# A change to a kernel

A Trainium2 kernel in raw Bass. Each change is traced through the code before it is run; then its result is given, and at the end why.

## The inputs

From the reference program:

~~~python
kernel_name = 'mk_sandwich_d1_jaxref_r8_4fcaf9'
~~~

The reference program's inputs, by name, type and shape:

~~~text
L0_attn_x: float32 [32, 256, 128]
L0_attn_in_proj_w: float32 [128, 512]
L0_attn_conv_w: float32 [256, 1, 3]
L0_attn_conv_b: float32 [256]
L0_attn_x_proj_w: float32 [256, 288]
L0_attn_dt_proj_w: float32 [256, 256]
L0_attn_dt_proj_b: float32 [256]
L0_attn_out_proj_w: float32 [256, 128]
L0_attn_A_log: float32 [256, 16]
L0_attn_D_param: float32 [256]
L0_ffn_gate_w: float32 [16, 128]
L0_ffn_Wg: float32 [16, 256, 128]
L0_ffn_Wu: float32 [16, 256, 128]
L0_ffn_Wd: float32 [16, 128, 256]
L0_ffn_Ws_g: float32 [256, 128]
L0_ffn_Ws_u: float32 [256, 128]
L0_ffn_Ws_d: float32 [128, 256]
~~~

## The kernel

This version passes the check below. Parts that the changes do not touch are left out, as marked.

~~~python
from contextlib import ExitStack
import numpy as np
import concourse.bass as bass
from concourse import mybir
F32 = mybir.dt.float32
BF16 = mybir.dt.bfloat16
ALU = mybir.AluOpType
ACT = mybir.ActivationFunctionType
AX = mybir.AxisListType
P = 128
EPS = 1e-5
LOG = "natural_log"
LOG_EXP = "natural_log_exp_and_others"
def build(nc, a, out):
    B, S, DM = a["x"].shape
    TOK = B * S
    TILES = TOK // P
    DI = a["w_z"].shape[1]
    H2 = DI // P
    NG = DI // 64
    NSP = 8
    PAIRS = B // 2
    N = 2 * S
    CH = N // P
    STEPS = H2 * 4
    ITEMS = 2 * STEPS
    SPI = 2
    x_v = a["x"].rearrange("b (c p) d -> p (b c) d", p=P)
    out_v = out.rearrange("b (c p) d -> p (b c) d", p=P)
    bc_rows = nc.dram_tensor("bc_rows", (2, 32, N), F32, kind="Internal").ap()
    with ExitStack() as top:
        def sb(name, shape, dt=F32, ctx=top):
            return ctx.enter_context(nc.sbuf_tensor(name, shape, dt))
        def sem(name, ctx=top):
            return ctx.enter_context(nc.semaphore(name))
        X = sb("X", [P, TILES, DM])
        ident = sb("ident", [P, P])
        stats = sb("stats", [P, TILES, 6])
        mv = sb("mv", [P, TILES, 2])
        lnv = sb("lnv", [P, TILES])
        rstd = sb("rstd", [P, TILES])
        eps = sb("eps", [P, 1])
        xhT = sb("xhT", [P, B, S + 2])
        O = xhT[:, :, 0:S].rearrange("p b (c d) -> p b c d", d=DM)
        x_back = [sem(f"x_back{i}") for i in range(2)]
        mamba(nc, a, X, xhT, O, ident, stats, mv, lnv, rstd, eps, x_v, bc_rows, x_back,
              dict(B=B, S=S, DM=DM, TILES=TILES, DI=DI, H2=H2, NG=NG, NSP=NSP, PAIRS=PAIRS, N=N,
                   CH=CH, STEPS=STEPS, ITEMS=ITEMS, SPI=SPI))
        experts(nc, a, X, O, xhT, ident, eps, out_v, x_back, dict(B=B, S=S, DM=DM, TILES=TILES))
def mamba(nc, a, X, xhT, O, ident, stats, mv, lnv, rstd, eps, x_v, bc_rows, x_back, k):
    B, S, DM, TILES, DI, H2, NG = (k[n] for n in ("B", "S", "DM", "TILES", "DI", "H2", "NG"))
# ... lines 52 to 58 stand in the diff
            return ctx.enter_context(nc.sbuf_tensor(name, shape, dt))
        def sem(name):
            return ctx.enter_context(nc.semaphore(name))
        w_z = sb("w_z", [P, DI])
        w_conv = sb("w_conv", [P, 3, DI])
        conv_b = sb("conv_b", [P, H2])
        w_delta = sb("w_delta", [P, 2, DI])
        w_bc = sb("w_bc", [P, 2, 32])
        dt_b = sb("dt_b", [P, H2])
        w_out = sb("w_out", [P, 2, DM])
        decay = sb("decay", [P, NG * NSP])
        dskip = sb("dskip", [P, H2])
        neg_ident = sb("neg_ident", [P, P])
        zeros = sb("zeros", [P, 2 * SPI, 1])
        skip_diag = sb("skip_diag", [P, H2, P])
        fold = sb("fold", [P, 64])
        uz = sb("uz", [P, 2, 4, N])
        dd = sb("dd", [P, 2, H2, N])
        delta, absx = dd[:, 0], dd[:, 1]
        relux = sb("relux", [P, H2, N])
        logx = sb("logx", [P, H2, N])
        dup = sb("dup", [P, 2, 2, H2, 2, N])
        bcf = sb("bcf", [32, N])
        b_dup = sb("b_dup", [P, 2, NSP, N])
        c_dup = X[:].rearrange("p (k t) d -> p k (t d)", k=2).rearrange("p k (s n) -> p k s n", s=NSP)
        states = sb("states", [P, RING, SPI, N])
        da = ctx.enter_context(nc.psum_tensor("da", [P, 3, SPI, N], F32))
        yp = ctx.enter_context(nc.psum_tensor("yp", [P, N], F32))
        mp = ctx.enter_context(nc.psum_tensor("mp", [P, N], F32))
        xh = dup[:, 1, 0].rearrange("p h g (c d) -> p (h g) c d", d=DM)
        w_xdT = dup[:, 1, 1, 0, 0, :].rearrange("p (k n) -> p k n", k=2)
        w_dt = dup[:, 1, 1, 0, 1, :].rearrange("p (k n) -> p k n", k=2)
        w_rest = dup[:, 1, 1, 1].rearrange("p g n -> p (g n)")
        w_u = w_rest[:, 0:DI]
# ... lines 93 to 95 left out
        QT, QP = TILES // 4, PAIRS // 4
# ... lines 97 to 102 left out
        id_zero = sem("id_zero")
        id_ready = sem("id_ready")
        pads_ready = sem("pads_ready")
        eps_ready = sem("eps_ready")
        exp_ready = sem("exp_ready")
        decay_ready = sem("decay_ready")
        wc_ready = sem("wc_ready")
        skip_ready = sem("skip_ready")
        wp_ready = sem("wp_ready")
        wd_ready = sem("wd_ready")
        stats_ready = sem("stats_ready")
        mv_ready = sem("mv_ready")
        ln_ready = sem("ln_ready")
        rstd_ready = sem("rstd_ready")
        xh_ready = sem("xh_ready")
        tp_ready = sem("tp_ready")
        tp_free = sem("tp_free")
        da_ready = sem("da_ready")
        dbu_ready = sem("dbu_ready")
        scan_done = sem("scan_done")
        hc_dve = sem("hc_dve")
        hc_pool = sem("hc_pool")
        sum_done = sem("sum_done")
        gate_done = sem("gate_done")
        mp_ready = sem("mp_ready")
        mp_free = sem("mp_free")
        silu_done = sem("silu_done")
        sp_exp = sem("sp_exp")
        sp_one = sem("sp_one")
        sp_log = sem("sp_log")
        sp_lost = sem("sp_lost")
        sp_sum = sem("sp_sum")
        zeros_set = sem("zeros_set")
        delta_ready = sem("delta_ready")
        du_ready = sem("du_ready")
        rows_out = [sem(f"rows_out{i}") for i in range(2)]
        b_in = [sem(f"b_in{i}") for i in range(2)]
# ... lines 140 to 146 stand in the diff
            if is_at(n, 0):
                return 9 + stage - (stage > OUT)
            if is_at(n, PAIRS - 1):
                return 8 * n + 6
            return 8 * n + 8 + stage
        def over_pairs(eng, body):
            body(0, 0, 0, True, False)
            with eng.Fori(0, (PAIRS - 4) // 2) as j:
                body(2 * j + 1, 1, j, False, False)
                body(2 * j + 2, 0, j + 1, False, False)
            for n in range(PAIRS - 3, PAIRS):
                body(n, n % 2, n // 2, False, n == PAIRS - 1)
        def item(i):
            return i // 8, SPI * (i % 8 // 2), i % 2
        ON_POOL = (1, 4, 7, 10, 13)
        POOL_C = len(ON_POOL)
        DVE_C = ITEMS - POOL_C
        BUFFER = (0, 1, 2, 0, 1, 2, 0, 2, 0, 2, 0, 1, 2, 0, 1, 2)
        SOFT, SOFT_FIRST, BEFORE_SOFT, AFTER_SOFT = 1, 2, 4, 11
        def on_pool(i):
            return i in ON_POOL
        def pool_c(n, i):
            return POOL_C * n + sum(j <= i for j in ON_POOL)
        def dve_c(n, i):
            return DVE_C * n + i + 1 - sum(j <= i for j in ON_POOL)
        def user_before(i):
            j = i - 1
            while BUFFER[j % ITEMS] != BUFFER[i]:
                j -= 1
            return j
        def soft(m):
            return da[:, SOFT_FIRST if is_at(m, 0) else SOFT]
# ... lines 179 to 185 stand in the diff
                if not (isinstance(no, int) and no == 0):
                    pe.wait_ge(mp_free, no)
                u = uz[:, 1 - par, 2:4, :]
                if stage in (CONV0, CONV1):
                    h = stage - CONV0
                    for tap in range(3):
                        last = nc.tensor.matmul(mp[:].rearrange("p (b t) -> p b t", b=2),
                                                w_conv[:, tap, h * P:(h + 1) * P],
                                                xhT[:, bass.ds(2 * m, 2), tap:tap + S], start=(tap == 0), stop=(tap == 2))
                elif stage in (Z0, Z1):
                    h = stage - Z0
                    last = nc.tensor.matmul(mp[:].rearrange("p (b t) -> p b t", b=2),
                                            w_z[:, h * P:(h + 1) * P],
                                            xhT[:, bass.ds(2 * m, 2), 1:S + 1], start=True, stop=True)
                elif stage in (DELTA0, DELTA1):
                    h = stage - DELTA0
                    pe.wait_ge(silu_done, m + 1)
                    for c in range(2):
                        last = nc.tensor.matmul(mp[:], w_delta[:, c, h * P:(h + 1) * P], u[:, c, :],
                                                start=(c == 0), stop=(c == 1))
                elif stage == BC:
                    for c in range(2):
                        last = nc.tensor.matmul(mp[0:32, :], w_bc[:, c, :], u[:, c, :], start=(c == 0), stop=(c == 1))
                last.then_inc(mp_ready, 1)
            def output(m, par, no):
                pe.wait_ge(mp_free, no)
                pe.wait_ge(gate_done, 2 * m + 2)
                for c in range(CH):
                    for h in range(H2):
                        last = nc.tensor.matmul(mp[:, c * DM:(c + 1) * DM], uz[:, par, h, c * P:(c + 1) * P],
                                                w_out[:, h, :], start=(h == 0), stop=(h == 1))
                last.then_inc(mp_ready, 1)
            def sums(m, par, step):
                h, q = step // 4, step % 4
                if q == 0:
                    if not (is_at(m, 0) and h == 0):
                        pe.wait_ge(gate_done, 2 * m + h)
                    nc.tensor.matmul(yp[:], skip_diag[:, h, :], uz[:, 1 - par, 2 + h, :], start=True, stop=False,
                                     skip_group_check=True)
                pe.wait_ge(hc_dve, dve_c(m, 2 * step + 1))
                if on_pool(2 * step) or on_pool(2 * step + 1):
                    pe.wait_ge(hc_pool, pool_c(m, 2 * step + 1))
                for s in range(SPI):
                    for i in range(2):
                        last = nc.tensor.matmul(yp[64 * i:64 * i + 64, :], fold[:], states[:, (2 * step + i) % RING, s, :],
                                                start=False, stop=(q == 3 and s == SPI - 1), skip_group_check=True)
                last.then_inc(sum_done, 1)
            def softplus(m):
                pe.wait_ge(sp_lost, m + 1)
                for h in range(H2):
                    nc.tensor.matmul(soft(m)[:, h, :], neg_ident[:], logx[:, h, :], start=False, stop=False,
                                     skip_group_check=True)
                    last = nc.tensor.matmul(soft(m)[:, h, :], neg_ident[:], relux[:, h, :], start=False, stop=True,
                                            skip_group_check=True)
                last.then_inc(sp_sum, 1)
            def turn(q):
                for n in range(QP * q, QP * q + QP):
                    pe.wait_ge(xh_ready, CH * (n + 1))
                    if n >= 4:
                        pe.wait_ge(tp_free, n - 3)
                    for c in range(CH):
                        last = nc.tensor.transpose(tp[:, n % 4, c * P:(c + 1) * P], xh[:, n % 4, c, :], ident[:])
                    last.then_inc(tp_ready, 1)
            pe.wait_ge(id_ready, 1)
            turn(0)
            pe.wait_ge(w_loaded, SMALL)
            pe.wait_ge(wc_ready, 1)
            pe.wait_ge(pads_ready, 2)
            pe.wait_ge(tp_free, 1)
            project(CONV0, 0, 0, before(CONV0))
            project(CONV1, 0, 0, before(CONV1))
            for c in range(2):
                for r in range(2):
                    last = nc.tensor.matmul(wp[:, c, 0:DI], w_xdT[:, r, c * P:(c + 1) * P], w_dt[:, r, :],
                                            start=(r == 0), stop=(r == 1))
            last.then_inc(wp_ready, 1)
            pe.wait_ge(wd_ready, 1)
            project(DELTA0, 0, 0, before(DELTA0))
            project(DELTA1, 0, 0, before(DELTA1))
            project(BC, 0, 0, before(BC))
            pe.wait_ge(skip_ready, H2 + 2)
            softplus(0)
            turn(1)
            project(Z0, 0, 0, before(Z0))
            turn(2)
            project(Z1, 0, 0, before(Z1))
            turn(3)
            for no, stage in enumerate((CONV0, CONV1)):
                project(stage, 1, 1, len(BEFORE) + no)
# ... lines 275 to 284 stand in the diff
                            output(n - 1, 1 - par, no)
                    elif s in (CONV0, CONV1):
                        if not is_at(n, PAIRS - 2, PAIRS - 1):
# ... lines 288 to 297 stand in the diff
        @block.scalar
        def _(act):
            def free(n, i):
                if on_pool(i):
                    act.wait_ge(scan_done, ITEMS * n + i + 1)
                else:
                    act.wait_ge(hc_dve, dve_c(n, i))
            def decays(n, par, uses, first, last, i):
                h, s0, g = item(i)
                factors = da[:, BUFFER[i]]
                if i in (0, 8):
                    act.wait_ge(dup_in[par][i // 8], 64 * uses + 64)
                j = user_before(i)
                if not (first and j < 0):
                    if i == AFTER_SOFT and not last:
                        act.wait_ge(du_ready, n + 2)
                    elif j >= 0:
                        free(n, j)
                    else:
                        free(n - 1, j + ITEMS)
                if (first and j < 0) or i == AFTER_SOFT or not on_pool(j % ITEMS):
                    nc.scalar.activation(first_columns(factors), zeros[:], ACT.Copy)
                src = dup[:, par, 0, h, g, :].rearrange("p (b t) -> p b t", b=2)
                for s in range(SPI):
                    col = (2 * h + g) * NSP + s0 + s
                    ins = nc.scalar.activation(factors[:, s, :].rearrange("p (b t) -> p b t", b=2)[:, :, 1:S], src[:, :, 1:S],
                                               ACT.Exp, scale=decay[:, col:col + 1])
                ins.then_inc(da_ready, 1)
            def evacuate(stage, m, par, no):
                act.wait_ge(mp_ready, no + 1)
                if stage in (CONV0, CONV1):
                    h = stage - CONV0
                    last = nc.scalar.activation(uz[:, 1 - par, 2 + h, :], mp[:], ACT.Identity, bias=conv_b[:, h:h + 1])
                elif stage in (Z0, Z1):
                    last = nc.scalar.activation(uz[:, par, stage - Z0, :], mp[:], ACT.Copy)
                elif stage in (DELTA0, DELTA1):
                    h = stage - DELTA0
                    nc.scalar.activation(absx[:, h, :], mp[:], ACT.Abs, bias=dt_b[:, h:h + 1])
                    last = nc.scalar.activation(relux[:, h, :], mp[:], ACT.Relu, bias=dt_b[:, h:h + 1])
                elif stage == OUT:
                    last = nc.scalar.activation(O[:, bass.ds(2 * m, 2)], mp[:].rearrange("p (b c d) -> p b c d", b=2, d=DM),
                                                ACT.Copy)
                last.then_inc(mp_free, 1)
# ... lines 341 to 343 left out
            def log(m):
                if not is_at(m, 0):
# ... lines 346 to 350 left out
            def softplus(m):
                act.wait_ge(sp_sum, m + 1)
                nc.scalar.activation(delta, soft(m), ACT.Copy, scale=-1.0).then_inc(delta_ready, 1)
            def parts(m, par, uses, no):
                act.wait_ge(mp_ready, no + 1)
                if not is_at(m, 0):
                    act.wait_ge(rows_out[1 - par], 16 * (uses + par))
# ... lines 358 to 370 left out
            act.dma_start(conv_rows, a["conv_w"].unsqueeze(0).broadcast_to([P, 3, DI])).then_inc(conv_loaded, 16)
# ... lines 372 to 377 left out
            evacuate(CONV0, 0, 0, before(CONV0))
            evacuate(CONV1, 0, 0, before(CONV1))
# ... lines 380 to 383 left out
            nc.scalar.preload_act_table_set(LOG_EXP)
            inverse(1, QT, TILES)
            evacuate(DELTA0, 0, 0, before(DELTA0))
            evacuate(DELTA1, 0, 0, before(DELTA1))
            negative_exp(0, before(DELTA1))
            log(0)
            parts(0, 0, 0, before(BC))
            softplus(0)
            turned(1)
            evacuate(Z0, 0, 0, before(Z0))
            turned(2)
            evacuate(Z1, 0, 0, before(Z1))
            turned(3)
            evacuate(CONV0, 1, 1, len(BEFORE))
            act.wait_ge(tp_free, PAIRS)
            act.wait_ge(decay_ready, 2)
            act.wait_ge(zeros_set, 1)
            def body(n, par, uses, first, last):
                nxt = uses + par if not isinstance(n, int) else (n + 1) // 2
                for s in range(STEPS):
                    for i in (2 * s, 2 * s + 1):
                        decays(n, par, uses, first, last, i)
                        if i == 6 and not last:
                            log(n + 1)
                    no = place(n, s - 1)
                    if s == 0:
                        if last:
                            act.wait_ge(mp_free, 8 * n + 6)
                            nc.scalar.activation(uz[:, par, 0:2, :], uz[:, par, 0:2, :], ACT.Silu).then_inc(silu_done, 1)
                        else:
                            evacuate(CONV1, n + 1, 1 - par, 8 if first else 8 * n + 7)
                            act.wait_ge(mp_free, 9 if first else 8 * n + 8)
                            nc.scalar.activation(uz[:, par, :, :], uz[:, par, :, :], ACT.Silu).then_inc(silu_done, 1)
                        nc.scalar.preload_act_table_set(LOG_EXP)
# ... lines 418 to 430 stand in the diff
                            act.wait_ge(dup_in[par][1], 64 * uses + 64)
                        evacuate(s - 1, n + 1, 1 - par, no)
                        if s == DELTA1 + 1:
                            negative_exp(n + 1, no)
            over_pairs(act, body)
            evacuate(OUT, PAIRS - 1, (PAIRS - 1) % 2, 8 * (PAIRS - 1) + 7)
            act.wait_ge(mp_free, 8 * (PAIRS - 1) + 8)
        @block.gpsimd
# ... lines 439 to 446 stand in the diff
            nc.gpsimd.memset(ident[:], 0.0).then_inc(id_zero, 1)
            pool.wait_ge(id_zero, 1)
            nc.gpsimd.affine_select(out=ident[:], in_=ident[:], compare_op=ALU.not_equal, fill=1.0,
                                    base=0, pattern=[[-1, P]], channel_multiplier=1).then_inc(id_ready, 1)
            nc.gpsimd.memset(xhT[:, :, 0:1], 0.0).then_inc(pads_ready, 1)
            nc.gpsimd.memset(xhT[:, :, SP1 - 1:SP1], 0.0).then_inc(pads_ready, 1)
            nc.gpsimd.memset(zeros[:], 0.0).then_inc(zeros_set, 1)
            def body(n, par, uses, first, last):
                for i in range(ITEMS):
                    h, s0, g = item(i)
                    if i in (0, 8):
                        pool.wait_ge(dup_in[par][h], 64 * uses + 64)
                    if i == 0:
                        pool.wait_ge(b_in[par], 32 * uses + 32)
                    if i % 2 == 0 and not (first and i < RING):
                        pool.wait_ge(sum_done, STEPS * n + (i - RING) // 2 + 1)
                    nc.gpsimd.tensor_tensor(states[:, i % RING], b_dup[:, par, s0:s0 + SPI, :],
                                            dup[:, par, 1, h, g, :].unsqueeze(1).broadcast_to([P, SPI, N]),
                                            ALU.mult).then_inc(dbu_ready, 1)
                    if on_pool((i - LAG) % ITEMS):
                        if i >= LAG:
                            times_c(n, par, uses, i - LAG)
                        elif not first:
                            times_c(n - 1, 1 - par, 0, i - LAG + ITEMS)
            over_pairs(pool, body)
            for i in ON_POOL:
                if i >= ITEMS - LAG:
                    times_c(PAIRS - 1, (PAIRS - 1) % 2, 0, i)
        @block.vector
        def _(dve):
            def times_c(n, par, i):
                s0 = item(i)[1]
                dve.wait_ge(scan_done, ITEMS * n + i + 1)
                nc.vector.tensor_tensor(states[:, i % RING], da[:, BUFFER[i]], c_dup[:, par, s0:s0 + SPI, :], ALU.mult
# ... lines 481 to 488 left out
            def gate(n, par, h):
                dve.wait_ge(sum_done, STEPS * n + 4 * h + 4)
# ... lines 491 to 507 left out
            nc.vector.memset(eps[:], EPS).then_inc(eps_ready, 1)
            dve.wait_ge(x_in[0], 16)
            statistics(0, QT)
            dve.wait_ge(w_loaded, SMALL)
            nc.vector.tensor_scalar(decay[:], decay[:], 60.0, None, ALU.min).then_inc(decay_ready, 1)
            dve.wait_ge(conv_loaded, 16)
            nc.vector.tensor_tensor(w_conv[:], conv_rows, w_u.unsqueeze(1).broadcast_to([P, 3, DI]), ALU.mult
                                    ).then_inc(wc_ready, 1)
            dve.wait_ge(id_ready, 1)
            for h in range(H2):
                nc.vector.tensor_scalar(skip_diag[:, h, :], ident[:], dskip[:, h:h + 1], None, ALU.mult).then_inc(skip_ready, 1)
            nc.vector.tensor_scalar(neg_ident[:], ident[:], -1.0, None, ALU.mult).then_inc(skip_ready, 1)
            nc.vector.tensor_tensor(fold[:], ident[:, 0:64], ident[:, 64:P], ALU.add).then_inc(skip_ready, 1)
            dve.wait_ge(rstd_ready, 1)
            norm(0)
            dve.wait_ge(exp_ready, 1)
            nc.vector.tensor_scalar(decay[:], decay[:], -1.0, None, ALU.mult).then_inc(decay_ready, 1)
            for i in range(1, 4):
                dve.wait_ge(x_in[i], 16)
                statistics(i * QT, (i + 1) * QT)
            dve.wait_ge(rstd_ready, 2)
            norm(1)
            lost(0)
            inputs(0, 0)
            norm(2)
            norm(3)
            def body(n, par, uses, first, last):
                for i in range(ITEMS):
                    ring, factors = states[:, i % RING], da[:, BUFFER[i]]
                    dve.wait_ge(da_ready, ITEMS * n + i + 1)
                    dve.wait_ge(dbu_ready, ITEMS * n + i + 1)
                    to = ring if on_pool(i) else factors
                    nc.vector.tensor_tensor_scan(to.rearrange("p s t -> p (s t)"), factors.rearrange("p s t -> p (s t)"),
                                                 ring.rearrange("p s t -> p (s t)"),
# ... lines 542 to 549 stand in the diff
                        gate(n - 1, 1 - par, 1)
                    if i == 6 and not last:
                        lost(n + 1)
                    if i == 9 and not last:
                        inputs(n + 1, 1 - par)
                    if i == 11:
                        gate(n, par, 0)
            over_pairs(dve, body)
            times_c(PAIRS - 1, (PAIRS - 1) % 2, ITEMS - 1)
            gate(PAIRS - 1, (PAIRS - 1) % 2, 1)
            dve.wait_ge(gate_done, 2 * PAIRS)
        @block.sync
# ... lines 562 to 570 stand in the diff
                        for sh in range(2):
                            sp.dma_start(dup[64 * sh:64 * sh + 64, par, :, h, g, :],
# ... lines 573 to 585 stand in the diff
                    sp.wait_ge(xh_ready, TILES // 2 * (m + 1))
# ... lines 587 to 593 stand in the diff
                    sp.wait_ge(w_loaded, SMALL)
                sp.dma_start(X[:, i * QT:(i + 1) * QT, :], x_v[:, i * QT:(i + 1) * QT, :]).then_inc(x_in[i], 16)
            spread(0, 0, 0)
            spread(1, 1, 0)
            with sp.Fori(0, (PAIRS - 2) // 2) as j:
                spread(2 * j + 2, 0, j + 1)
                spread(2 * j + 3, 1, j + 1)
# ... lines 601 to 607 stand in the diff
                sp.wait_ge(hc_pool, POOL_C * (PAIRS - 1 + i))
                sp.dma_start(X[:, half, :], x_v[:, half, :]).then_inc(x_back[i], 16)
def experts(nc, a, X, O, xhT, ident, eps, out_v, x_back, k):
    B, S, DM, TILES = (k[n] for n in ("B", "S", "DM", "TILES"))
    E, F = a["wgT"].shape[1:]
    CAP = int(S * 2.0 / E)
    FH = F // P
    PAIRS, N, CH = B // 2, 2 * S, 2 * S // P
    GB = P // E
    GROUPS = B // GB
    SLOTS = E * CAP
    EG = SLOTS // P
    Y = O
    with ExitStack() as ctx:
        def sb(name, shape, dt=F32, c=ctx):
            return c.enter_context(nc.sbuf_tensor(name, shape, dt))
        def ps(name, shape, c):
            return c.enter_context(nc.psum_tensor(name, shape, F32))
        def sems(c, *names):
            return [c.enter_context(nc.semaphore(n)) for n in names]
        mvf = sb("mvf", [P, TILES, 2])
        rstdf = sb("rstdf", [P, TILES])
        gate_wT = sb("gate_wT", [P, E])
        wsgT = sb("wsgT", [P, F])
        wsuT = sb("wsuT", [P, F])
        wsdT = sb("wsdT", [P, FH, DM])
        mask_e = sb("mask_e", [P, E])
        mask_b = sb("mask_b", [P, GB])
        pick_b = sb("pick_b", [P, GB, P], BF16)
        row_t = sb("row_t", [P, S])
        col_t = sb("col_t", [P, 2])
        idx_x = sb("idx_x", [P, GROUPS, SLOTS], BF16)
        slot_i = sb("slot_i", [P, EG, GROUPS, GB])
        slot_w = sb("slot_w", [P, EG, GROUPS, GB])
        def normed(dve, dst, t):
            return nc.vector.tensor_scalar(dst, X[:, bass.ds(t, 1), :], mvf[:, bass.ds(t, 1), 0], rstdf[:, bass.ds(t, 1)],
                                           ALU.subtract, ALU.mult)
        with ExitStack() as c:
            G4 = 4
            GP, GT = PAIRS // G4, TILES // G4
# ... lines 648 to 655 left out
            hT = sb("hT", [P, GP, N], c=c)
            gl = sb("gl", [P, FH, N], c=c)
            hs = sb("hs", [P, FH, N], c=c)
            tp, lp, yp = ps("tp3", [P, N], c), ps("lp3", [P, N], c), ps("yp3", [P, N], c)
            gp, up = ps("gp", [P, FH, N], c), ps("up", [P, FH, N], c)
# ... lines 661 to 671 left out
            me = mask_e[:].unsqueeze(2).broadcast_to([P, E, CAP])
# ... lines 673 to 686 left out
                with eng.Fori(0, G4 - 2) as j:
                    body(j + 1)
            LAST = range(PAIRS - GP, PAIRS)
            @block.sync
            def _(sp):
                for tile, name in ((gate_wT, "gate_wT"), (wsgT, "wsgT"), (wsuT, "wsuT"), (wsdT, "wsdT")):
                    sp.dma_start(tile[:], a[name]).then_inc(wf_loaded, 16)
            @block.gpsimd
            def _(pool):
                nc.gpsimd.memset(mask_e[:], 0.0).then_inc(ones_set, 1)
                nc.gpsimd.memset(mask_b[:], 1.0).then_inc(ones_set, 1)
                nc.gpsimd.iota(i_t[:], pattern=[[1, S]], base=0, channel_multiplier=0).then_inc(iota_ready, 1)
                nc.gpsimd.iota(i_p[:], pattern=[[P, 2]], base=0, channel_multiplier=1).then_inc(iota_ready, 1)
                pool.wait_ge(ones_set, 2)
                nc.gpsimd.affine_select(out=mask_b[:], in_=mask_b[:], compare_op=ALU.is_ge, fill=0.0, base=0,
                                        pattern=[[-E, GB]], channel_multiplier=1).then_inc(masks_ready, 1)
                pool.wait_ge(masks_ready, 1)
                nc.gpsimd.affine_select(out=mask_b[:], in_=mask_b[:], compare_op=ALU.is_ge, fill=0.0, base=E - 1,
                                        pattern=[[E, GB]], channel_multiplier=-1).then_inc(masks_ready, 1)
                for n in range(GB):
                    if n:
                        pool.wait_ge(masks_ready, n + 2)
                    nc.gpsimd.affine_select(out=mask_e[:], in_=mask_e[:], compare_op=ALU.not_equal, fill=1.0,
                                            base=-E * n, pattern=[[-1, E]], channel_multiplier=1).then_inc(masks_ready, 1)
                for half in range(2):
                    pool.wait_ge(x_back[half], 16)
                    with pool.Fori(half * PAIRS // 2, (half + 1) * PAIRS // 2) as n:
                        pool.wait_ge(on_ready, CH * n + CH)
                        gx = X[:, bass.ds(CH * n, CH), :].rearrange("p (b c) d -> p b c d", c=2)
                        nc.gpsimd.tensor_tensor(gx, gx, O[:, bass.ds(2 * n, 2)], ALU.add).then_inc(x_ready, 1)
                for g in range(GROUPS):
                    pool.wait_ge(found, GROUPS * (CAP // 8 - 1) + g + 1)
                    nc.gpsimd.tensor_tensor(w_x[:, g].rearrange("p (e c) -> p e c", e=E), me,
                                            best[:, g].unsqueeze(1).broadcast_to([P, E, CAP]), ALU.mult).then_inc(w_expanded, 1)
# ... lines 721 to 726 stand in the diff
                    act.wait_ge(l_ready, g + 1)
                    nc.scalar.activation(r[:, bass.ds(g * GT, GT)], lno[:, l, bass.ds(g * GT, GT)], ACT.Exp,
                                         scale=-0.5).then_inc(r_ready, 1)
                def inverse_o(g):
                    inverse(g, mvo, rstdo, 0, mo_ready, lo_ready, ro_ready)
                def inverse_x(g):
                    inverse(g, mvf, rstdf, 1, mx_ready, lx_ready, rx_ready)
                def turned(n, i):
                    act.wait_ge(tp_ready, n + 1)
                    if not is_at(n, 0, 1, 2, 3):
                        act.wait_ge(up_ready, FH * (n - 3))
                    nc.scalar.activation(hT[:, i, :], tp[:], ACT.Copy).then_inc(hT_ready, 1)
                def gelus(n):
                    for h in range(FH):
                        act.wait_ge(gp_ready, FH * n + h + 1)
                        if not is_at(n, 0):
                            act.wait_ge(hs_ready, FH * (n - 1) + h + 1)
                        nc.scalar.activation(gl[:, h], gp[:, h], ACT.Gelu).then_inc(gl_ready, 1)
                def evacuate(n):
                    act.wait_ge(yp_ready, n + 1)
                    nc.scalar.activation(Y[:, bass.ds(2 * n, 2)], yp[:].rearrange("p (b c d) -> p b c d", b=2, d=DM),
                                         ACT.Copy).then_inc(yp_free, 1)
                def body(g):
                    for i in range(GP):
                        n = GP * g + i
                        gelus(n)
                        if i == 1:
                            inverse_o(g + 1)
                        if i < 3:
                            turned(n + 1, i + 1)
                            evacuate(n)
                        else:
                            inverse_x(g + 1)
# ... lines 760 to 774 left out
                act.wait_ge(yp_free, PAIRS)
            @block.vector
            def _(dve):
# ... lines 778 to 802 left out
                def norm(n, par):
                    if not is_at(n, 0, 1):
# ... lines 805 to 812 left out
                def products(n):
                    if not is_at(n, 0):
# ... lines 815 to 819 left out
                def body(g):
                    for i in range(GP):
# ... lines 822 to 828 left out
                        elif i == 1:
                            norm_o(g + 1)
                        elif i == 2:
# ... lines 832 to 842 left out
                nc.vector.tensor_copy(pick_b[:], mask_b[:].unsqueeze(2).broadcast_to([P, GB, P])).then_inc(copied, 1)
# ... lines 844 to 854 left out
                dve.wait_ge(lp_free, PAIRS)
# ... lines 856 to 858 left out
                nc.vector.tensor_tensor(L[:], L[:], top[:].unsqueeze(2).broadcast_to(wide), ALU.subtract).then_inc(soft, 1)
# ... lines 860 to 867 left out
                for h in range(2):
                    nc.vector.tensor_tensor(scores[:, h], lv[:, h], dv[:, h].unsqueeze(2).broadcast_to([P, B, E]),
# ... lines 870 to 889 left out
                for g in range(GROUPS):
                    nc.vector.tensor_tensor(idx_x[:, g].rearrange("p (e c) -> p e c", e=E), me,
                                            best_f[:, g].unsqueeze(1).broadcast_to([P, E, CAP]), ALU.mult).then_inc(expanded, 1)
# ... lines 893 to 898 left out
            def _(pe):
                def turn(n, par):
                    pe.wait_ge(xf_ready, n + 1)
                    if not is_at(n, 0):
# ... lines 903 to 906 left out
                def logits(n, k):
                    pe.wait_ge(hT_ready, n + 1)
                    if not is_at(n, 0):
# ... lines 910 to 914 left out
                def gate_up(n, k):
                    for h in range(FH):
                        if not is_at(n, 0):
# ... lines 918 to 923 left out
                def down(n):
                    pe.wait_ge(hs_ready, FH * n + FH)
                    if not is_at(n, 0):
# ... lines 927 to 972 left out
        def load_weights(sp, n, par):
            for tile, name in zip(weights, ("wgT", "wuT", "wdT")):
                sp.dma_start(tile[:, par], a[name][:, bass.ds(n, 1)]).then_inc(w_in[par], 16)
# ... lines 976 to 980 left out
def by_two(eng, count, body, tail=1):
    body(0, 0)
    with eng.Fori(0, (count - tail) // 2) as j:
        body(2 * j + 1, 1)
        body(2 * j + 2, 0)
    for n in range(count - tail, count):
        body(n, n % 2)
def is_at(n, *values):
    return isinstance(n, int) and n in values
def gather(nc, XG, normed, idx_x, pick_b, col_t, load_weights, k):
    E, B, CAP = XG.shape[1:]
    SLOTS, GB, DM = E * CAP, pick_b.shape[1], k["DM"]
    with ExitStack() as c:
# ... lines 994 to 1007 left out
        def _(sp):
            load_weights(sp, 0, 0)
            load_weights(sp, 1, 1)
        @block.tensor
        def _(pe):
            def indices(n, par, g, b):
                if not is_at(n, 0, 1):
# ... lines 1015 to 1017 left out
            def take(n, par):
                if not is_at(n, 0, 1):
# ... lines 1020 to 1043 left out
        def _(act):
            def index_copy(n, par):
                act.wait_ge(ip_ready, n + 1)
                if not is_at(n, 0, 1):
# ... lines 1048 to 1052 left out
            def middle(n, par):
                act.wait_ge(rest_ready, n + 1)
                if not is_at(n, 0, 1):
                    act.wait_ge(xp_ready, n - 1)
                nc.scalar.activation(x_lo[:, par:par + 1, 0], xt[:, bass.ds(n, 1)], ACT.Copy).then_inc(mid_ready, 1)
            def body(n, par):
                if not is_at(n, B - 2, B - 1):
                    index_copy(n + 2, par)
                    middle(n + 2, par)
                if not is_at(n, B - 4, B - 3, B - 2, B - 1):
# ... lines 1063 to 1075 left out
        def _(dve):
# ... lines 1077 to 1079 left out
            def body(n, par):
                dve.wait_ge(ib_ready, n + 1)
                if not is_at(n, 0, 1):
# ... lines 1083 to 1086 left out
                if not is_at(n, B - 4, B - 3, B - 2, B - 1):
# ... lines 1088 to 1092 left out
        def _(pool):
# ... lines 1094 to 1100 left out
            def body(n, par):
                if not is_at(n, B - 2, B - 1):
                    low(n + 2, par)
                if not is_at(n, B - 4, B - 3, B - 2, B - 1):
# ... lines 1105 to 1112 left out
def run_experts(nc, XG, XO, first_out, weights, w_in, load_weights):
    E, B, CAP = XG.shape[1:]
# ... lines 1115 to 1118 left out
    DM = wd.shape[3]
    BT = P // CAP
    EP = P // CAP
    with ExitStack() as c:
# ... lines 1123 to 1132 left out
        def _(sp):
            with sp.Fori(0, E // 2 - 1) as j:
                for par in range(2):
                    n = 2 * j + 2 + par
                    sp.wait_ge(dp_ready, 2 * n - 2)
                    load_weights(sp, n, par)
        @block.tensor
        def _(pe):
            def up_gate(n, par, chunk):
                k = 2 * n + chunk
                for h in range(FH):
                    if not is_at(k, 0):
# ... lines 1145 to 1148 left out
            def down(n, par, chunk):
                k = 2 * n + chunk
                pe.wait_ge(hx_ready, FH * k + FH)
                if not is_at(k, 0, 1):
# ... lines 1153 to 1158 left out
            def expert(n, par, uses, last=False):
                up_gate(n, par, 1)
                down(n, par, 0)
                if not last:
                    pe.wait_ge(w_in[1 - par], 48 * uses + 48)
# ... lines 1164 to 1171 left out
            expert(E - 1, 1, 0, last=True)
        @block.scalar
        def _(act):
            def gelus(k):
                for h in range(FH):
                    act.wait_ge(gp_ready, FH * k + h + 1)
                    if not is_at(k, 0):
                        act.wait_ge(hx_ready, FH * (k - 1) + h + 1)
                    nc.scalar.activation(gl[:, h], gp[:, h], ACT.Gelu).then_inc(gl_ready, 1)
            def put_away(n, e, chunk, dst):
                act.wait_ge(dp_ready, 2 * n + chunk + 1)
                for b in range(BT):
                    to = dst[CAP * e:CAP * e + CAP, :, CB * chunk:CB * chunk + CB, :].rearrange(
# ... lines 1185 to 1187 left out
            def group(g, dst):
                for e in range(EP):
                    n = EP * g + e
                    gelus(2 * n + 1)
                    put_away(n, e, 0, dst)
                    if not is_at(n, E - 1):
                        gelus(2 * n + 2)
                    put_away(n, e, 1, dst)
# ... lines 1196 to 1202 left out
        def _(dve):
            def body(k, par):
                for h in range(FH):
                    dve.wait_ge(gl_ready, FH * k + h + 1)
                    dve.wait_ge(up_ready, FH * k + h + 1)
                    if not is_at(k, 0, 1):
# ... lines 1209 to 1212 left out
def scatter(nc, X, Y, made, row_t, slot_i, slot_w, eps, out_v, k):
    S, DM, TILES = k["S"], k["DM"], k["TILES"]
    B, EG = k["B"], len(made)
# ... lines 1216 to 1221 left out
    with ExitStack() as c:
# ... lines 1223 to 1229 left out
        yp = c.enter_context(nc.psum_tensor("yss", [P, 2, 512], F32))
# ... lines 1231 to 1236 left out
        def _(pe):
            def body(n, par):
                pe.wait_ge(put_dve, n + 1)
                pe.wait_ge(put_act, n + 1)
                if not is_at(n, 0, 1):
# ... lines 1242 to 1249 left out
        def _(act):
            def places(n, par):
# ... lines 1252 to 1254 left out
                if not is_at(n, 0, 1):
# ... lines 1256 to 1261 left out
            nc.scalar.preload_act_table_set(LOG)
# ... lines 1263 to 1278 left out
        def _(dve):
            def places(n, par):
                if not is_at(n, 0, 1):
# ... lines 1282 to 1286 left out
            def body(n, par):
# ... lines 1288 to 1291 left out
                if not is_at(n, B - 1, B - 2):
# ... lines 1293 to 1334 left out
        def _(sp):
            with sp.Fori(0, G4) as g:
                sp.wait_ge(x_dve, g + 1)
                sp.wait_ge(x_pool, g + 1)
                tiles = bass.ds(2 * GB * g, 2 * GB)
                sp.dma_start(out_v[:, tiles, :], X[:, tiles, :]).then_inc(stored, 16)
            sp.wait_ge(stored, 16 * G4)
# ... lines 1342 to 1355 left out
def lay_out(inputs):
    i = {n.removeprefix("L0_"): np.asarray(v) for n, v in inputs.items()}
    DI, E, F, D = i["attn_out_proj_w"].shape[0], *i["ffn_Wg"].shape
    def rows(w):
# ... lines 1360 to 1362 left out
    return {
# ... lines 1364 to 1368 left out
        "w_xdT": rows(wx[:, 0:DI].T),
        "w_dt": rows(i["attn_dt_proj_w"]),
        "w_bc": rows(bc),
        "dt_b": np.ascontiguousarray(i["attn_dt_proj_b"].reshape(-1, P).T),
        "w_out": rows(i["attn_out_proj_w"]),
# ... lines 1374 to 1383 left out
~~~

## The check

Each version is built for the chip and then run in the instruction-level simulator with its race detector on. The run must end, and the outputs must be finite and agree with the reference within bounds. A version can fail by a data race, a semaphore race, a deadlock, NaN or inf, wrong values, a read of memory that it has not written, or a refusal by the build. The simulator fills memory that was never written with NaN and refuses most reads of bytes that still belong to an earlier tile. The race detector takes semaphore waits and drains, with what follows from them, as order. Queue order serves between TensorE's matmuls and transposes, except in the row-tile case below; on another engine it does not order a compute instruction's write after an earlier compute instruction's read, whatever the distance. It also counts as data races, when nothing orders them, two engines on one PSUM bank and 32-partition quadrant, reads included; two matmuls from different row tiles of one tiling mode into one bank and quadrant; and two Pool instructions in which different Q7 cores both read or both write the same 16 partitions, the cores being counted from each operand's start partition. A wait on an engine's compute instruction covers its earlier compute instructions. Most reads of SBUF or PSUM bytes last written under another tensor's name are refused, padding included.

## Change 1, to the kernel above

~~~diff
--- before.py
+++ after.py
@@ -52,7 +52,7 @@
     NSP, PAIRS, N, CH, STEPS, ITEMS, SPI = (
         k[n] for n in ("NSP", "PAIRS", "N", "CH", "STEPS", "ITEMS", "SPI"))
     RING = 8
-    LAG = 4
+    LAG = 2
     SP1 = S + 2
     with ExitStack() as ctx:
         def sb(name, shape, dt=F32):
@@ -140,7 +140,7 @@
         c_in = [sem(f"c_in{i}") for i in range(2)]
         dup_in = [[sem(f"dup_in{i}{h}") for h in range(H2)] for i in range(2)]
         block = ctx.enter_context(nc.Block())
-        DELTA0, DELTA1, OUT, BC, Z0, Z1, CONV0, CONV1 = range(8)
+        DELTA0, DELTA1, BC, OUT, Z0, Z1, CONV0, CONV1 = range(8)
         BEFORE = (CONV0, CONV1, DELTA0, DELTA1, BC, Z0, Z1)
         before = BEFORE.index
         def place(n, stage):
@@ -179,7 +179,7 @@
         def first_columns(v):
             return v.rearrange("p h (b t) -> p (h b) t", b=2)[:, :, 0:1]
         def rows_count(m):
-            return before(BC) + 1 if is_at(m, 0) else 8 * m + 4
+            return before(BC) + 1 if is_at(m, 0) else place(0, BC) + 1 if is_at(m, 1) else 8 * m + BC + 1
         @block.tensor
         def _(pe):
             def project(stage, m, par, no):
@@ -275,10 +275,8 @@
             pe.wait_ge(tp_free, PAIRS)
             def body(n, par, uses, first, last):
                 for s in range(STEPS):
-                    if s == 0 and not first:
-                        sums(n - 1, 1 - par, STEPS - 1)
-                    if s in (1, 2):
-                        sums(n, par, s - 1)
+                    if s == 3 and not last:
+                        softplus(n + 1)
                     no = place(n, s)
                     if s == OUT:
                         if not first:
@@ -288,10 +286,10 @@
                             project(s, n + 2, par, no)
                     elif not last:
                         project(s, n + 1, 1 - par, no)
-                    if s > 2:
+                    if s:
                         sums(n, par, s - 1)
-                    if s == 3 and not last:
-                        softplus(n + 1)
+                    elif not first:
+                        sums(n - 1, 1 - par, STEPS - 1)
             over_pairs(pe, body)
             sums(PAIRS - 1, (PAIRS - 1) % 2, STEPS - 1)
             output(PAIRS - 1, (PAIRS - 1) % 2, 8 * (PAIRS - 1) + 7)
@@ -418,13 +416,14 @@
                     elif s == OUT + 1:
                         if not first:
                             evacuate(OUT, n - 1, 1 - par, no)
+                        if not last:
+                            softplus(n + 1)
                     elif s == CONV0 + 1:
                         if not is_at(n, PAIRS - 2, PAIRS - 1):
                             evacuate(CONV0, n + 2, par, no)
                     elif last:
                         pass
                     elif s == BC + 1:
-                        softplus(n + 1)
                         parts(n + 1, 1 - par, nxt, no)
                     else:
                         if s == DELTA0 + 1:
@@ -439,8 +438,8 @@
         def _(pool):
             def times_c(n, par, uses, i):
                 s0 = item(i)[1]
-                if i == ON_POOL[0]:
-                    pool.wait_ge(c_in[par], 32 * uses + 32)
+                if i in (1, 4):
+                    pool.wait_ge(c_in[par], 64 * uses + (32 if i == 1 else 64))
                 pool.wait_ge(scan_done, ITEMS * n + i + 1)
                 nc.gpsimd.tensor_tensor(states[:, i % RING], states[:, i % RING], c_dup[:, par, s0:s0 + SPI, :], ALU.mult
                                         ).then_inc(hc_pool, 1)
@@ -542,8 +541,8 @@
                                                  0.0, ALU.mult, ALU.add).then_inc(scan_done, 1)
                     if i == 0 and not first:
                         times_c(n - 1, 1 - par, ITEMS - 1)
-                    if i == 1:
-                        dve.wait_ge(c_in[par], 32 * uses + 32)
+                    if i in (1, 5):
+                        dve.wait_ge(c_in[par], 64 * uses + (32 if i == 1 else 64))
                     if i and not on_pool(i - 1):
                         times_c(n, par, i - 1)
                     if i == 3 and not first:
@@ -562,9 +561,11 @@
         def _(sp):
             def spread(m, par, uses):
                 rows = bc_rows[par].rearrange("(k s) n -> k s n", k=4)
-                def broadcast(dst, first, arrived):
+                def broadcast(dst, first, states, arrived):
+                    count = states.stop - states.start
                     for sh in range(2):
-                        sp.dma_start(dst[64 * sh:64 * sh + 64], rows[first + sh].unsqueeze(0).broadcast_to([64, NSP, N])
+                        sp.dma_start(dst[64 * sh:64 * sh + 64, states],
+                                     rows[first + sh, states].unsqueeze(0).broadcast_to([64, count, N])
                                      ).then_inc(arrived, 16)
                 def channels(h):
                     for g in range(2):
@@ -573,13 +574,13 @@
                                          dd[64 * g:64 * g + 64, :, h]).then_inc(dup_in[par][h], 16)
                 if not is_at(m, 0, 1):
                     sp.wait_ge(b_in[par], 32 * uses)
-                    sp.wait_ge(c_in[par], 32 * uses)
+                    sp.wait_ge(c_in[par], 64 * uses)
                     sp.wait_ge(dbu_ready, ITEMS * m - ITEMS)
                     sp.wait_ge(da_ready, ITEMS * m - ITEMS)
                 sp.wait_ge(mp_free, rows_count(m))
                 sp.dma_start(bc_rows[par], bcf[:]).then_inc(rows_out[par], 16)
                 sp.wait_ge(rows_out[par], 16 * uses + 16)
-                broadcast(b_dup[:, par], 2, b_in[par])
+                broadcast(b_dup[:, par], 2, slice(0, NSP), b_in[par])
                 sp.wait_ge(du_ready, m + 1)
                 channels(0)
                 if is_at(m, 0, 1):
@@ -587,7 +588,8 @@
                 else:
                     sp.wait_ge(hc_pool, POOL_C * (m - 1))
                     sp.wait_ge(hc_dve, DVE_C * m - DVE_C)
-                broadcast(c_dup[:, par], 0, c_in[par])
+                for half in range(2):
+                    broadcast(c_dup[:, par], 0, slice(half * NSP // 2, (half + 1) * NSP // 2), c_in[par])
                 channels(1)
             for i in range(4):
                 if i == 1:
@@ -601,7 +603,7 @@
             for i in range(2):
                 sp.wait_ge(rows_out[i], 16 * PAIRS // 2)
                 sp.wait_ge(b_in[i], 32 * PAIRS // 2)
-                sp.wait_ge(c_in[i], 32 * PAIRS // 2)
+                sp.wait_ge(c_in[i], 64 * PAIRS // 2)
             for i in range(2):
                 half = slice(i * TILES // 2, (i + 1) * TILES // 2)
                 sp.wait_ge(hc_dve, DVE_C * (PAIRS - 1 + i))
@@ -721,6 +723,7 @@
             @block.scalar
             def _(act):
                 def inverse(g, mvt, r, l, ready, l_ready, r_ready):
+                    nc.scalar.preload_act_table_set(LOG_EXP)
                     act.wait_ge(ready, 2 * g + 2)
                     nc.scalar.activation(lno[:, l, bass.ds(g * GT, GT)], mvt[:, bass.ds(g * GT, GT), 1], ACT.Ln,
                                          scale=1.0 / P, bias=eps[:, 0:1]).then_inc(l_ready, 1)
~~~

### Trace

**Step 1. Hunks in order.**
- `LAG = 2`: Pool's multiply by C runs two items after the item's own B product, not four. Touches `states`, `hc_pool`.
- `BC` and `OUT` swap: BC is 2, OUT is 3. Touches the `place` indices of BC and OUT, `mp_ready`, `mp_free`.
- `rows_count`: a separate case for pair 1, and a formula in `BC`.
- PE body: `softplus(n + 1)` moves to the start of s == 3. The sums always follow the projection. Touches `yp`, `mp`, `da` buffer 1.
- ACT body: `softplus(n + 1)` moves from BC + 1 to OUT + 1, after the OUT evacuation.
- Pool and DVE waits on `c_in` become `64 * uses + 32` and `64 * uses + 64`.
- SP: `broadcast` takes a slice of states. C goes out as two halves, and `c_in` totals 64 per use.
- Expert `inverse`: a preload of `LOG_EXP` is added.

**Step 2. LAG.** Does every Pool item still get its multiply? `if on_pool((i - LAG) % ITEMS)` with items 1, 4, 7, 10, 13 fires at i = 3, 6, 9, 12, 15, all inside the same body. The branch for n - 1 never fires, and the tail test `i >= ITEMS - LAG` (14) selects nothing. Each call waits `scan_done` ≥ 16n + i + 1, whose scan needs only `dbu_ready` of item i, already issued. The count stays five per pair, so `pool_c` matches.

**Step 3. The mp numbering.** The prologue uses 0 to 6, then CONV0 and CONV1 of pair 1 use 7 and 8. Body 0 skips OUT: `9 + stage - (stage > OUT)` gives 9, 10, 11 for DELTA0, DELTA1, BC, then 12 to 15 for Z0 to CONV1. Body 1 gives 16 to 23, with OUT at 19. Body PAIRS - 2 lacks the CONVs and ends at 8(PAIRS - 1) + 5, so the last body's OUT is 8n + 6, as `place` returns. ACT uses `place(n, s - 1)`, and its order is DELTA0, DELTA1, BC, OUT, Z0, the same as PE's.

`rows_count`: pair 0 gives 5. Pair 1 gives 9 + 2 + 1 = 12, where BC is number 11. Pair 2 gives 16 + 3 = 19, where BC is 8 + 8 + 2 = 18. All agree.

**Step 4. Can the moved sums and softplus form a cycle?** In body n at s = 0, PE runs DELTA0 of n + 1, which waits `silu_done` n + 2. ACT reaches that Silu after decays 0 and 1. Decay 0 frees on the scan of item 13 of n - 1. Decay 1 frees on `hc_dve` of item 14, done at DVE i = 15. Those scans need B product 14 of n - 1, which needs `sum_done` 8(n - 1) + 4, long met. Step 7 of n - 1 is then summed at the end of s = 0. Pool's B product 6 waits `sum_done` 8n, exactly that sum. No circle arises.

At s = 3 PE waits `sp_lost` from DVE's `lost(n + 1)` at i = 6. DVE gets there with decays 0 to 6, B products 0 to 6 and `gate(n - 1, ...)` at i = 3, needing step 7 of n - 1. ACT's log follows decay 6, after `negative_exp` at s = 2. None of these needs PE's s = 3. Step 1's sum is issued at s = 2, before it. The bodies of `log` and `lost` are partly left out, so their inner waits are not judged.

Then `output(n - 1)` waits `gate_done` 2n from DVE i = 3, and BC's evacuation at ACT s = 3. ACT's decay 7 there needs `hc_dve` of item 5, at DVE i = 6. ACT's softplus at s = 4 waits `sp_sum`, which PE issued before the output. `inputs(n + 1)` at DVE i = 9 needs that delta, and ACT's decays 8 and 9 need only `hc_dve` of 6 and the scan of 7. Decay 11 then waits `du_ready`. It all moves.

**Step 5. Soft buffer and delta.** `BUFFER` holds 1 at items 4 and 11, and the soft group sits between them. `du_ready` at `AFTER_SOFT` closes the read of `soft` before decay 11. `delta` is overwritten at s = 4; ACT has by then waited `dup_in[par][1]` ≥ 64 * uses + 64, so the older DMA reads have landed.

**Step 6. The C halves: shapes.** `slice(0, 4)` and `slice(4, 8)`. `rows[first + sh, states]` is [4, N], broadcast to [64, 4, N], the shape of the destination slice. Items 0 to 3 use states 0 to 3; items 4 to 7 use states 4 to 7. DVE waits at i = 1 before `times_c(0)` and at i = 5 before `times_c(5)`; Pool waits at items 1 and 4. The total is 4 DMAs × 16 = 64, matching SP's `64 * uses` and the ending `64 * PAIRS // 2`.

**Step 7. Does 32 mean the first half has landed?** SP issues
`for half in range(2): broadcast(c_dup[:, par], 0, slice(...), c_in[par])`
with no wait between the halves. For pair 0, four DMAs each add 16 to `c_in[0]`: half 0 low and high partitions, then half 1 low and high. DVE at i = 1 does `dve.wait_ge(c_in[par], 64 * uses + (32 if i == 1 else 64))`, that is ≥ 32.

Any mix of increments can reach 32: both DMAs of half 1, or one from each half. The Trainium skill's DMA page says completion is not FIFO per issuing engine, and that with two DMAs in flight on one semaphore a threshold can pass before the earlier has fully landed. Being on one SP queue is therefore no order. DVE's `times_c(0)` reads states 0 and 1 of `c_dup`, bytes the half-0 DMAs may still be writing.

Was such a partial wait already there? Before, `c_in` rose by 32 per use and was waited at 32, the full sum of what was in flight. `dup_in[par][h]` has a semaphore per h for the same reason, and `x_in[i]` is one per load. SP's `c_in` wait at the next use keeps uses apart, but not halves within a use. Nothing printed closes it. Pool's wait at item 1 has the same fault.

**Step 8. The expert preload.** `preload_act_table_set(LOG_EXP)` already appears on the scalar engine with the same name; it takes no tensor. It changes no value and no semaphore.

**Step 9. Weighing.** The renumbering, the moved softplus and sums, and the shorter lag hold. The fault is the 32 of 64 wait on `c_in`, present from pair 0 on every schedule as a wait that different increments can meet. The possible early read of `c_dup` is its consequence. The forecast is that the race detector reports a semaphore race on `c_in`.

Verdict before the run: it fails with a semaphore race (chance of passing: 13 in 100).

### Result

The version failed with a semaphore race.

~~~text
SemaphoreRace: Pool (I-1656) waits for semaphore $147 c_in0 >= 32, which can be met by SP (I-2880) (incremented it to 16), SP (I-2881) (incremented it to 32) and also by SP (I-2882) (incremented it to 48), SP (I-2883) (incremented it to 64): on hardware the wait may pass after either.
~~~

## Trying a fix

Step 7 of the trace found this fault. The message's Pool wait is `c_in0` >= 32; SP's I-2880 and I-2881 reach it, or I-2882 and I-2883 instead. Each half needs its own semaphore. DVE's wait has the same slip and is mended too.

~~~diff
--- before.py
+++ after.py
@@ -138,5 +138,5 @@
         rows_out = [sem(f"rows_out{i}") for i in range(2)]
         b_in = [sem(f"b_in{i}") for i in range(2)]
-        c_in = [sem(f"c_in{i}") for i in range(2)]
+        c_in = [[sem(f"c_in{i}{h}") for h in range(2)] for i in range(2)]
         dup_in = [[sem(f"dup_in{i}{h}") for h in range(H2)] for i in range(2)]
         block = ctx.enter_context(nc.Block())
@@ -440,5 +440,5 @@
                 s0 = item(i)[1]
                 if i in (1, 4):
-                    pool.wait_ge(c_in[par], 64 * uses + (32 if i == 1 else 64))
+                    pool.wait_ge(c_in[par][i // 4], 32 * uses + 32)
                 pool.wait_ge(scan_done, ITEMS * n + i + 1)
                 nc.gpsimd.tensor_tensor(states[:, i % RING], states[:, i % RING], c_dup[:, par, s0:s0 + SPI, :], ALU.mult
@@ -543,5 +543,5 @@
                         times_c(n - 1, 1 - par, ITEMS - 1)
                     if i in (1, 5):
-                        dve.wait_ge(c_in[par], 64 * uses + (32 if i == 1 else 64))
+                        dve.wait_ge(c_in[par][i // 5], 32 * uses + 32)
                     if i and not on_pool(i - 1):
                         times_c(n, par, i - 1)
@@ -575,5 +575,6 @@
                 if not is_at(m, 0, 1):
                     sp.wait_ge(b_in[par], 32 * uses)
-                    sp.wait_ge(c_in[par], 64 * uses)
+                    for half in range(2):
+                        sp.wait_ge(c_in[par][half], 32 * uses)
                     sp.wait_ge(dbu_ready, ITEMS * m - ITEMS)
                     sp.wait_ge(da_ready, ITEMS * m - ITEMS)
@@ -590,5 +591,5 @@
                     sp.wait_ge(hc_dve, DVE_C * m - DVE_C)
                 for half in range(2):
-                    broadcast(c_dup[:, par], 0, slice(half * NSP // 2, (half + 1) * NSP // 2), c_in[par])
+                    broadcast(c_dup[:, par], 0, slice(half * NSP // 2, (half + 1) * NSP // 2), c_in[par][half])
                 channels(1)
             for i in range(4):
@@ -604,5 +605,6 @@
                 sp.wait_ge(rows_out[i], 16 * PAIRS // 2)
                 sp.wait_ge(b_in[i], 32 * PAIRS // 2)
-                sp.wait_ge(c_in[i], 64 * PAIRS // 2)
+                for half in range(2):
+                    sp.wait_ge(c_in[i][half], 32 * PAIRS // 2)
             for i in range(2):
                 half = slice(i * TILES // 2, (i + 1) * TILES // 2)
~~~

Each half now adds 32 per use to its own semaphore, and every wait asks for the full sum. SP waits for both halves before reusing the rows, so later uses cannot stand in. Pool items 1 and 4 and DVE's waits at 1 and 5 select halves 0 and 1. Two more semaphores are needed, a small risk; a fault hidden behind the reordered softplus or a left-out line is the larger one, yet the printed order holds. Chance of passing: 87 in 100.

The patched version passed the check.

The run confirms that nothing the check tests still fails; the patched version was not run on a chip. The patch cures the fault: each half is awaited by its own full count, and both halves and the early start on the first stay. The message names Pool's wait alone; DVE's was mended in the same patch, so no run shows it reported by itself.

## Why change 1 failed

The deciding rule is in the Trainium skill's DMA page: completion is not FIFO per issuing engine, and with two DMAs in flight on one semaphore a wait for part of their sum can pass before the earlier has fully landed. Before the change, the readers waited for the full 32 per use.

A chip could be harmed too: the page reports stale data, seen in one test program on trn2, when two DMAs in flight share one semaphore.

The trace in hindsight. The forecast was right, decided in step 7. Two side remarks overstate. Step 2 says the scan "needs only `dbu_ready` of item i"; DVE also waits `da_ready` at `ITEMS * n + i + 1`. Step 4 says decays 8 and 9 "need only `hc_dve` of 6 and the scan of 7"; decay 8 also waits `dup_in[par][1]` at `64 * uses + 64`. Neither touches the finding. Step 4 admits that `log` and `lost` are partly unseen; step 5's `du_ready` closing rests on the left-out body of `inputs`. The patched version keeps `LAG = 2`, the stage order and the moved softplus, so the check accepts them there.

To carry over. When one load is split into several DMAs on one semaphore and a reader waits for part of the total, check that no DMA outside that part can supply any of that count before the part has landed. Where one can, give each part its own semaphore and wait for it in full, wait for the whole total, or issue the later part only after a wait for the earlier one's completion.
